# A change to a kernel

A Trainium2 kernel in Tile for eight cores. Each change is traced through the code before it is run; then its result is given, and at the end why.

## The inputs

From the reference program:

~~~python
kernel_name = 'mk_prb_d1_jaxref_r4_d49618'
~~~

The reference program's inputs, by name, type and shape, before any split over the cores:

~~~text
L0_attn_x: bfloat16 [8, 1024, 256]
L0_attn_W_in: bfloat16 [256, 512]
L0_attn_b_in: bfloat16 [512]
L0_attn_conv_w: bfloat16 [256, 1, 4]
L0_attn_conv_b: bfloat16 [256]
L0_attn_W_bc: bfloat16 [256, 32]
L0_attn_b_bc: bfloat16 [32]
L0_attn_W_dt: bfloat16 [256, 256]
L0_attn_b_dt: bfloat16 [256]
L0_attn_A_log: bfloat16 [256, 16]
L0_attn_D: bfloat16 [256]
L0_attn_W_out: bfloat16 [256, 256]
L0_attn_b_out: bfloat16 [256]
L0_attn_ln_g: bfloat16 [256]
L0_attn_ln_b: bfloat16 [256]
L0_ffn_gate_w: bfloat16 [256, 8]
L0_ffn_w1: bfloat16 [8, 256, 512]
L0_ffn_b1: bfloat16 [8, 512]
L0_ffn_ln1_g: bfloat16 [8, 512]
L0_ffn_ln1_b: bfloat16 [8, 512]
L0_ffn_w2: bfloat16 [8, 512, 256]
L0_ffn_b2: bfloat16 [8, 256]
L0_ffn_ln_g: bfloat16 [256]
L0_ffn_ln_b: bfloat16 [256]
~~~

## The kernel

This version passes the check below.

~~~python
from concourse import bass, mybir
from concourse.masks import make_identity
BF = mybir.dt.bfloat16
F32 = mybir.dt.float32
I32 = mybir.dt.int32
U32 = mybir.dt.uint32
ALU = mybir.AluOpType
ACT = mybir.ActivationFunctionType
AX = mybir.AxisListType
ENG = mybir.EngineType
EPS = 1e-5
NT = 8
NS = 23
BATCHES = [list(range(0, 6)), list(range(6, 12)), list(range(12, 18)), list(range(18, 23))]
LOOK = 14
def input_shard_spec():
    e8 = ("core_a", "core_b", "hbm")
    return {"L0_attn_x": (e8, None, None), "L0_ffn_w1": (e8, None, None), "L0_ffn_w2": (e8, None, None)}
def sync_dep(tc, a, b):
    tc.add_manual_dep(a.ins, b.ins.name, mybir.DependencyInfo(mybir.DependencyClass.Sync, mybir.DependencyReason.DATA), reason="dram rows")
def kernel(tc, ins, outs):
    nc = tc.nc
    V, S, G, T = nc.vector, nc.scalar, nc.gpsimd, nc.tensor
    dma = nc.sync.dma_start
    i_ = lambda n: ins["L0_" + n]
    with (
        tc.sbuf_pool(name="const", bufs=1) as cp,
        tc.sbuf_pool(name="work", bufs=1) as wp,
        tc.psum_pool(name="psum", bufs=1) as pp,
        tc.tile_pool(name="dram", bufs=1, space=bass.MemoryType.DRAM) as dp,
        tc.manual_schedule(engines={ENG.Activation, ENG.PE, ENG.DVE, ENG.Pool, ENG.SP}),
    ):
        banks = [pp.tile([128, 512], F32, name=f"bank{i}") for i in range(4)]
        turn = [0]
        def view(b, off, shape, dt):
            n = 1
            for d in shape[1:]:
                n *= d
            cols = n if dt == F32 else n // 2
            a = banks[b][:, off:off + cols]
            if dt != F32:
                a = a.bitcast(dt)
            if len(shape) == 3:
                a = a.rearrange("p (a b) -> p a b", a=shape[1])
            elif len(shape) == 4:
                a = a.rearrange("p (a b c) -> p a b c", a=shape[1], b=shape[2])
            return a
        def pm(shape, dt, name):
            turn[0] += 1
            return view(turn[0] % 4, 0, shape, dt)
        halves = [0]
        def ph2(shape, dt):
            halves[0] += 1
            h = halves[0] % 8
            return view(h // 2, 256 * (h % 2), shape, dt)
        def spin(n):
            for _ in range(n):
                T.matmul(banks[0][:], fill[:, 0:128], fill[:], start=True, stop=True)
        ident = cp.tile([128, 128], BF, name="ident")
        make_identity(nc, ident[:])
        eps_c = cp.tile([128, 1], F32, name="eps_c")
        V.memset(eps_c[:], EPS)
        ones = cp.tile([128, 128], BF, name="ones")
        V.memset(ones[:], 1.0)
        fill = cp.tile([128, 512], BF, name="fill")
        V.memset(fill[:], 0.0)
        spin(13)
        x_sb = cp.tile([128, NT, 256], BF, name="x_sb", tag="x_sb")
        xv = i_("attn_x")[0].rearrange("(k p) d -> p k d", p=128)
        w_in = cp.tile([128, 2, 512], BF, name="w_in")
        a_log = cp.tile([128, 2, 16], BF, name="a_log")
        dma(out=a_log[:], in_=i_("attn_A_log")[:, :].rearrange("(k p) n -> p k n", p=128))
        dma(out=x_sb[:, 0:2, :], in_=xv[:, 0:2, :])
        dma(out=x_sb[:, 2:4, :], in_=xv[:, 2:4, :])
        cw = cp.tile([128, 2, 4], BF, name="cw")
        dma(out=cw[:], in_=i_("attn_conv_w")[:, 0, :].rearrange("(k p) j -> p k j", p=128))
        dma(out=w_in[:], in_=i_("attn_W_in")[:, :].rearrange("(k p) o -> p k o", p=128))
        cv = cp.tile([128, 10], BF, name="cv")
        for nm, a, b in (("attn_b_in", 0, 4), ("attn_conv_b", 4, 6), ("attn_b_dt", 6, 8), ("attn_D", 8, 10)):
            dma(out=cv[:, a:b], in_=i_(nm)[:].rearrange("(k p) -> p k", p=128))
        dma(out=x_sb[:, 4:8, :], in_=xv[:, 4:8, :])
        gate_w = cp.tile([128, 2, 8], BF, name="gate_w")
        dma(out=gate_w[:], in_=i_("ffn_gate_w")[:, :].rearrange("(k p) o -> p k o", p=128))
        w_bc = cp.tile([128, 2, 32], BF, name="w_bc")
        dma(out=w_bc[:], in_=i_("attn_W_bc")[:, :].rearrange("(k p) o -> p k o", p=128))
        w_dt = cp.tile([128, 2, 256], BF, name="w_dt")
        dma(out=w_dt[:], in_=i_("attn_W_dt")[:, :].rearrange("(k p) o -> p k o", p=128))
        wraw = cp.tile([128, 4096], BF, name="wraw", tag="wraw")
        w1o = wraw[:, 0:1024].rearrange("p (k h) -> p k h", k=2)
        pid = nc.sync.partition_id()
        w1first = cp.tile([128, 2, 512], BF, name="w1first")
        G.memset(w1first[:], 0.0)
        dma(out=w1o[:, 0, :], in_=i_("ffn_w1")[0, 1:129, :])
        dma(out=w1o[0:127, 1, :], in_=i_("ffn_w1")[0, 129:256, :])
        dma(out=w1o[127:128, 1, :], in_=i_("ffn_b1")[bass.ds(pid, 1), :])
        dma(out=w1first[:, 0, :], in_=i_("ffn_w1")[0, 0, :].partition_broadcast(128))
        dma(out=w1first[0:127, 1, :], in_=i_("ffn_w1")[0, 0, :].partition_broadcast(127))
        w2o = wraw[:, 1024:2048].rearrange("p (k d) -> p k d", k=4)
        dma(out=w2o, in_=i_("ffn_w2")[0].rearrange("(k p) d -> p k d", p=128))
        b_bcc = cp.tile([16, 1], BF, name="b_bcc")
        dma(out=b_bcc[:], in_=i_("attn_b_bc")[16:32].unsqueeze(1))
        b_bcr = cp.tile([128, 32], BF, name="b_bcr")
        V.memset(b_bcr[:], 0.0)
        dma(out=b_bcr[0:1, :], in_=i_("attn_b_bc")[:].unsqueeze(0))
        gown = cp.tile([128, 512], BF, name="gown")
        dma(out=gown[:], in_=i_("ffn_ln1_g")[bass.ds(pid, 1), :].rearrange("o h -> (o h)").partition_broadcast(128))
        l1col = cp.tile([128, 4], BF, name="l1col")
        dma(out=l1col[:], in_=i_("ffn_ln1_b")[bass.ds(pid, 1), :].rearrange("o (j p) -> p (o j)", p=128))
        zt = cp.tile([128, 256], BF, name="zt")
        V.memset(zt[:], 0.0)
        xs_d = dp.tile([NS * 128, 256], BF, name="xs_d")
        ys_d = dp.tile([NS * 128, 256], BF, name="ys_d")
        dma(out=xs_d[:, :].rearrange("(j p) d -> p j d", p=128), in_=zt[:].unsqueeze(1).to_broadcast([128, NS, 256]))
        b2e = cp.tile([128, 256], BF, name="b2e")
        V.memset(b2e[:], 0.0)
        b_outr = cp.tile([128, 256], BF, name="b_outr")
        V.memset(b_outr[:], 0.0)
        cwf = cp.tile([128, 2, 4], F32, name="cwf")
        G.tensor_copy(cwf[:], cw[:])
        dconv = cp.tile([128, 2, 4, 128], BF, name="dconv")
        for h in range(2):
            for j in range(4):
                G.tensor_scalar(dconv[:, h, j, :], ident[:], cwf[:, h, j:j + 1], None, op0=ALU.mult)
        cvf = cp.tile([128, 10], F32, name="cvf")
        G.tensor_copy(cvf[:], cv[:])
        b_in, conv_b, b_dt, dvec = cvf[:, 0:4], cvf[:, 4:6], cvf[:, 6:8], cvf[:, 8:10]
        b_bccf = cp.tile([16, 1], F32, name="b_bccf")
        G.tensor_copy(b_bccf[:], b_bcc[:])
        xs = cp.tile([128, 2, 1027], BF, name="xs", tag="xs")
        V.memset(xs[:, :, 0:3], 0.0)
        mhalf = cp.tile([128, 8], F32, name="mhalf")
        V.memset(mhalf[:], -0.5)
        lst = cp.tile([128, 128], BF, name="lst")
        iota8 = cp.tile([128, 8], F32, name="iota8")
        iotas = cp.tile([1, NS], F32, name="iotas")
        G.affine_select(out=lst[:], in_=ones[:], compare_op=ALU.is_gt, fill=0.0, base=0, pattern=[[1, 128]], channel_multiplier=-1)
        G.iota(iota8[:], [[1, 8]], base=0, channel_multiplier=0, allow_small_or_imprecise_dtypes=True)
        G.iota(iotas[:], [[1, NS]], base=0, channel_multiplier=0, allow_small_or_imprecise_dtypes=True)
        G.tensor_tensor(w1o, w1o, w1first[:], op=ALU.subtract)
        mv = cp.tile([128, NT, 2], F32, name="mv")
        xn = cp.tile([128, NT, 257], BF, name="xn")
        V.memset(xn[:, :, 256:257], 1.0)
        xnT = cp.tile([128, 2, 1024], BF, name="xnT", tag="xnT")
        rstd0 = cp.tile([128, NT], F32, name="rstd0")
        sts = {}
        def ln_stats(k):
            sts[k] = wp.tile([128, 6], F32, name="st", bufs=4)
            V.bn_stats(sts[k][:], x_sb[:, k, :])
        def ln_aggr(k):
            V.bn_aggr(mv[:, k, :], sts[k][:])
        def ln_sqrt(c):
            S.activation(rstd0[:, c * 4:c * 4 + 4], mv[:, c * 4:c * 4 + 4, 1], ACT.Sqrt, bias=eps_c[:])
        def ln_pow(c):
            r = rstd0[:, c * 4:c * 4 + 4]
            G.tensor_scalar(r, mv[:, c * 4:c * 4 + 4, 1], EPS, None, op0=ALU.add)
            G.tensor_tensor(r, r, mhalf[:, 0:4], op=ALU.pow)
        def ln_apply(c):
            for k in range(c * 4, c * 4 + 4):
                V.tensor_scalar(xn[:, k, 0:256], x_sb[:, k, :], mv[:, k, 0:1], rstd0[:, k:k + 1], op0=ALU.subtract, op1=ALU.mult)
        def x_trans(c, kp, act):
            pt = pm([128, 2, 2, 128], BF, "pt")
            for kk in range(2):
                k = c * 4 + kp * 2 + kk
                for h in range(2):
                    T.transpose(pt[:, h, kk, :], xn[:, k, h * 128:(h + 1) * 128], ident[:])
            k0 = c * 4 + kp * 2
            o, p = xnT[:, :, k0 * 128:(k0 + 2) * 128], pt[:].rearrange("p h k t -> p h (k t)")
            S.activation(o, p, ACT.Identity) if act else V.tensor_copy(o, p)
        CS = [slice(0, 512), slice(512, 1024)]
        gate = cp.tile([128, 2, 1024], BF, name="gate")
        xc = cp.tile([128, 2, 1024], BF, name="xc")
        dt = cp.tile([128, 2, 1024], BF, name="dt")
        u = cp.tile([128, 2, 1024], BF, name="u", tag="u")
        uT = cp.tile([128, NT, 256], BF, name="uT")
        btok = cp.tile([128, NT, 16], F32, name="btok")
        cT = cp.tile([16, 1024], BF, name="cT")
        c_d = dp.tile([16, 1024], BF, name="c_d")
        cbc = {}
        def in_proj(c, o):
            p = pm([128, 512], F32, "pin")
            for k in range(2):
                T.matmul(p[:], w_in[:, k, o * 128:(o + 1) * 128], xnT[:, k, CS[c]], start=k == 0, stop=k == 1)
            return p
        def ssm_in(c, h, act):
            p = in_proj(c, h)
            o = xs[:, h, 3 + c * 512:3 + (c + 1) * 512]
            if act:
                S.activation(o, p[:], ACT.Identity, bias=b_in[:, h:h + 1])
            else:
                V.tensor_scalar(o, p[:], b_in[:, h:h + 1], None, op0=ALU.add)
        def conv(c, h):
            p = pm([128, 512], F32, "pcv")
            for j in range(4):
                T.matmul(p[:], dconv[:, h, j, :], xs[:, h, c * 512 + j:c * 512 + j + 512], start=j == 0, stop=j == 3)
            S.activation(xc[:, h, CS[c]], p[:], ACT.Silu, bias=conv_b[:, h:h + 1])
        def gate_in(c, o):
            p = in_proj(c, 2 + o)
            S.activation(gate[:, o, CS[c]], p[:], ACT.Silu, bias=b_in[:, 2 + o:3 + o])
        def c_proj(c, act):
            sl = CS[c]
            p = pm([128, 512], F32, "pct")
            for k in range(2):
                T.matmul(p[:16, :], w_bc[:, k, 16:32], xc[:, k, sl], start=k == 0, stop=k == 1)
            if act:
                S.activation(cT[:, sl], p[:16, :], ACT.Identity, bias=b_bccf[:, 0:1])
            else:
                V.tensor_scalar(cT[:, sl], p[:16, :], b_bccf[:, 0:1], None, op0=ALU.add)
            dma(out=c_d[:, sl], in_=cT[:, sl])
        def c_bcast(c, q):
            t = wp.tile([128, 4, 512], BF, name="cbc", bufs=4)
            dma(out=t[:], in_=c_d[q * 4:q * 4 + 4, CS[c]].partition_broadcast(128))
            cbc[c, q] = t
        def b_proj(c):
            pb = pm([128, 4, 16], F32, "pb")
            for k in range(4):
                tk = slice(c * 512 + k * 128, c * 512 + (k + 1) * 128)
                for kk in range(2):
                    T.matmul(pb[:, k, :], xc[:, kk, tk], w_bc[:, kk, 0:16], start=kk == 0, stop=False)
                T.matmul(pb[:, k, :], ones[:], b_bcr[:, 0:16], start=False, stop=True)
            late["pb"] = pb
            if c == 0:
                b_evac(0)
        def b_evac(c=1):
            V.tensor_copy(btok[:, c * 4:c * 4 + 4, :], late["pb"][:])
        def dt_proj(c, h):
            sl = CS[c]
            p = pm([128, 512], F32, "pdt")
            for k in range(2):
                T.matmul(p[:], w_dt[:, k, h * 128:(h + 1) * 128], xc[:, k, sl], start=k == 0, stop=k == 1)
            S.activation(dt[:, h, sl], p[:], ACT.Softplus, bias=b_dt[:, h:h + 1])
        def u_mul(c, h):
            V.tensor_tensor(u[:, h, CS[c]], dt[:, h, CS[c]], xc[:, h, CS[c]], op=ALU.mult)
        def u_trans(c, kp, act):
            pt = view(2 + kp, 0, [128, 2, 2, 128], BF)
            for h in range(2):
                for kk in range(2):
                    k = c * 4 + kp * 2 + kk
                    T.transpose(pt[:, kk, h, :], u[:, h, k * 128:(k + 1) * 128], ident[:])
            k0 = c * 4 + kp * 2
            o, p = uT[:, k0:k0 + 2, :], pt[:].rearrange("p k h t -> p k (h t)")
            S.activation(o, p, ACT.Identity) if act else V.tensor_copy(o, p)
        dD = cp.tile([128, 2, 128], BF, name="dD")
        w_out = cp.tile([128, 2, 256], BF, name="w_out")
        def bcast(name, n):
            t = cp.tile([128, n], BF, name="bc_" + name)
            dma(out=t[:], in_=i_(name)[:].partition_broadcast(128))
            return t
        late = {}
        def late_loads():
            dma(out=b2e[:8, :], in_=i_("ffn_b2")[:, :])
            dma(out=w_out[:], in_=i_("attn_W_out")[:, :].rearrange("(k p) o -> p k o", p=128))
            dma(out=b_outr[0:1, :], in_=i_("attn_b_out")[:].unsqueeze(0))
            for n in ("attn_ln_g", "attn_ln_b", "ffn_ln_g", "ffn_ln_b"):
                late[n] = bcast(n, 256)
        def expert_biases():
            b2s = cp.tile([8, 1], F32, name="b2s")
            V.tensor_reduce(b2s[:], b2e[:8], axis=AX.X, op=ALU.add)
            V.tensor_scalar(b2s[:], b2s[:], 1.0 / 256, None, op0=ALU.mult)
            V.tensor_scalar(b2e[:8], b2e[:8], b2s[:], None, op0=ALU.subtract)
        def out_weights():
            wos = cp.tile([128, 2], F32, name="wos")
            V.tensor_reduce(wos[:], w_out[:], axis=AX.X, op=ALU.add)
            V.tensor_scalar(wos[:], wos[:], 1.0 / 256, None, op0=ALU.mult)
            for k in range(2):
                V.tensor_scalar(w_out[:, k, :], w_out[:, k, :], wos[:, k:k + 1], None, op0=ALU.subtract)
        def out_bias():
            bos = cp.tile([1, 1], F32, name="bos")
            V.tensor_reduce(bos[:], b_outr[0:1, :], axis=AX.X, op=ALU.add)
            V.tensor_scalar(bos[:], bos[:], 1.0 / 256, None, op0=ALU.mult)
            V.tensor_scalar(b_outr[0:1, :], b_outr[0:1, :], bos[:, 0:1], None, op0=ALU.subtract)
        xb = x_sb
        def residual():
            beb = cp.tile([128, 256], BF, name="beb")
            V.tensor_tensor(beb[:], late["attn_ln_b"][:], late["ffn_ln_b"][:], op=ALU.add)
            late["beb"] = beb
        def residual_add(q):
            ks = slice(2 * q, 2 * q + 2)
            V.tensor_tensor(xb[:, ks, :], x_sb[:, ks, :], late["beb"][:].unsqueeze(1).to_broadcast([128, 2, 256]), op=ALU.add)
        m8 = cp.tile([128, NT, 8], F32, name="m8")
        ix = cp.tile([128, NT, 8], U32, name="ix")
        ixf = cp.tile([128, NT, 2], F32, name="ixf")
        oh = cp.tile([128, NT * 2, 8], F32, name="oh")
        ohv = oh[:].rearrange("p (k s) e -> p k s e", s=2)
        mask = cp.tile([128, 9, 8], BF, name="mask")
        mf = mask[:].rearrange("p k e -> p (k e)")
        cum = cp.tile([128, 9, 8], F32, name="cum")
        pr = cp.tile([128, NT, 2, 8], F32, name="pr")
        pos = cp.tile([128, NT, 2], U32, name="pos")
        eti = cp.tile([1, NS], I32, name="eti")
        wts = cp.tile([128, NT, 2], F32, name="wts")
        combb = cp.tile([128, NT, 8], BF, name="combb")
        combT = cp.tile([128, NT, 128], BF, name="combT")
        def route_top():
            V.memset(mask[:, 8, :], 0.0)
            for k in range(NT):
                V.max(m8[:, k, :], lg[:, k, :])
            for k in range(NT):
                V.max_index(ix[:, k, :], m8[:, k, :], lg[:, k, :])
        def route_mask():
            V.tensor_copy(ixf[:], ix[:, :, 0:2])
            V.tensor_tensor(oh[:], iota8[:].unsqueeze(1).to_broadcast([128, NT * 2, 8]), ixf[:].rearrange("p k s -> p (k s)").unsqueeze(2).to_broadcast([128, NT * 2, 8]), op=ALU.is_equal)
            V.tensor_tensor(mask[:, 0:8, :], ohv[:, :, 0, :], ohv[:, :, 1, :], op=ALU.add)
        def route_count():
            pc = pm([128, 9, 8], F32, "pc")
            pcf = pc[:].rearrange("p k e -> p (k e)")
            T.matmul(pcf, lst[:], mf, start=True, stop=False, skip_group_check=True)
            for s in range(1, 9):
                T.matmul(pcf[:, s * 8:72], ones[:], mf[:, 0:72 - s * 8], start=False, stop=s == 8, skip_group_check=True)
            V.tensor_copy(cum[:], pc[:])
        def route_pos():
            ti = cp.tile([128, 8], I32, name="ti")
            V.tensor_scalar(ti[:], cum[:, 8, :], 127.0, None, op0=ALU.add)
            V.tensor_scalar(ti[:], ti[:], 7, None, op0=ALU.logical_shift_right)
            tf = cp.tile([128, 8], F32, name="tf")
            V.tensor_copy(tf[:], ti[:])
            one8 = cp.tile([128, 8], F32, name="one8")
            V.memset(one8[:], 1.0)
            tinc = cp.tile([128, 8], F32, name="tinc")
            V.tensor_tensor_scan(tinc[:], one8[:], tf[:], 0.0, op0=ALU.mult, op1=ALU.add)
            base = cp.tile([128, 8], F32, name="base")
            V.tensor_tensor(base[:], tinc[:], tf[:], op=ALU.subtract)
            V.tensor_scalar(base[:], base[:], 128.0, None, op0=ALU.mult)
            V.tensor_tensor(cum[:, 0:8, :], cum[:, 0:8, :], base[:].unsqueeze(1).to_broadcast([128, 8, 8]), op=ALU.add)
            V.tensor_tensor(pr[:], ohv, cum[:, 0:8, :].unsqueeze(2).to_broadcast([128, 8, 2, 8]), op=ALU.mult)
            posf = cp.tile([128, NT, 2], F32, name="posf")
            V.tensor_reduce(posf[:], pr[:], axis=AX.X, op=ALU.add)
            V.tensor_copy(pos[:], posf[:])
            late["tinc"] = tinc
        def route_tiles():
            cmp = cp.tile([1, NS, 8], F32, name="cmp")
            V.tensor_tensor(cmp[:], late["tinc"][0:1, :].unsqueeze(1).to_broadcast([1, NS, 8]), iotas[:].unsqueeze(2).to_broadcast([1, NS, 8]), op=ALU.is_le)
            etf = cp.tile([1, NS], F32, name="etf")
            V.tensor_reduce(etf[:], cmp[:], axis=AX.X, op=ALU.add)
            V.tensor_scalar(eti[:], etf[:], 7.0, None, op0=ALU.min)
        def route_w1():
            V.tensor_tensor(wts[:, :, 1], m8[:, :, 1], m8[:, :, 0], op=ALU.subtract)
            S.activation(wts[:, :, 1], wts[:, :, 1], ACT.Exp)
        def route_w2():
            V.tensor_scalar(wts[:, :, 0], wts[:, :, 1], 1.0, None, op0=ALU.add)
            V.reciprocal(wts[:, :, 0], wts[:, :, 0])
            V.tensor_tensor(wts[:, :, 1], wts[:, :, 1], wts[:, :, 0], op=ALU.mult)
            V.tensor_tensor(pr[:], ohv, wts[:].unsqueeze(3).to_broadcast([128, NT, 2, 8]), op=ALU.mult)
            V.tensor_tensor(combb[:], pr[:, :, 0, :], pr[:, :, 1, :], op=ALU.add)
            V.memset(combT[:], 0.0)
        def route_comb():
            ptc = pm([128, NT, 128], BF, "ptc")
            for k in range(NT):
                T.transpose(ptc[:8, k, :], combb[:, k, :], ident[:])
            S.activation(combT[:8], ptc[:8], ACT.Identity)
        scat = []
        def scatter(k):
            for s in range(2):
                ii = G.indirect_dma_start(out=xs_d[:, :], out_offset=bass.IndirectOffsetOnAxis(ap=pos[:, k, s:s + 1], axis=0), in_=xn[:, k, 1:257], in_offset=None)
                if scat:
                    tc.declare_no_dep(ii.ins, group="scat", reason="rows are distinct")
                tc.add_to_no_dep_group("scat", ii.ins)
                scat.append(ii)
        xg = []
        def load_slots(b):
            tl = BATCHES[b]
            t = cp.tile([128, len(tl), 256], BF, name=f"xg{b}")
            ld = dma(out=t[:], in_=xs_d[tl[0] * 128:(tl[-1] + 1) * 128, :].rearrange("(j p) d -> p j d", p=128))
            for sc in scat:
                sync_dep(tc, ld, sc)
            xg.append(t)
        pay = cp.tile([128, 520 + 2048], BF, name="pay", tag="pay")
        mview = pay[:, 0:512].rearrange("p (k d) -> p k d", k=2)
        w1g = pay[:, 512:1536].rearrange("p (k h) -> p k h", k=2)
        l1f = pay[:, 1536:1544].bitcast(F32)
        w2c = pay[:, 1544:2568].rearrange("p (k d) -> p k d", k=4)
        w1c = wraw[:, 2048:3072].rearrange("p (k h) -> p k h", k=2)
        w1T = wraw[:, 3072:4096].rearrange("p (j d) -> p j d", j=4)
        rs = cp.tile([128, 8], F32, name="rs")
        sqj = wp.tile([128, 512], BF, name="sqj", bufs=1)
        def w1_sums():
            for k in range(2):
                S.activation(sqj[:], w1o[:, k, :], ACT.Identity, scale=-1.0 / 512, accum_out=rs[:, k:k + 1])
        def w2_sums():
            for k in range(4):
                S.activation(sqj[:, 0:256], w2o[:, k, :], ACT.Identity, scale=-1.0 / 256, accum_out=rs[:, 2 + k:3 + k])
        def w1_centre():
            for k in range(2):
                S.activation(w1c[:, k, :], w1o[:, k, :], ACT.Identity, bias=rs[:, k:k + 1])
        def w_fold():
            for k in range(2):
                G.tensor_tensor(w1g[:, k, :], w1c[:, k, :], gown[:], op=ALU.mult)
            G.tensor_copy(l1f, l1col[:])
        def w2_fold():
            for k in range(4):
                G.tensor_scalar(w2c[:, k, :], w2o[:, k, :], rs[:, 2 + k:3 + k], None, op0=ALU.add)
        def m_trans():
            pt = pm([128, 4, 256], BF, "pwt")
            for j in range(4):
                for k in range(2):
                    T.transpose(pt[:, j, k * 128:(k + 1) * 128], w1c[:, k, j * 128:(j + 1) * 128], ident[:])
            S.activation(w1T, pt[:], ACT.Identity)
        def m_mul():
            for k in range(2):
                p = pm([128, 256], F32, "pM")
                for j in range(4):
                    T.matmul(p[:], w1T[:, j, k * 128:(k + 1) * 128], w1T[:, j, :], start=j == 0, stop=j == 3)
                S.activation(mview[:, k, 0:256], p[:], ACT.Identity, scale=1.0 / 512)
        pg_ = {}
        def gating():
            pg = pm([128, NT, 8], F32, "pg")
            for k in range(NT):
                for kk in range(2):
                    T.matmul(pg[:, k, :], xnT[:, kk, k * 128:(k + 1) * 128], gate_w[:, kk, :], start=kk == 0, stop=kk == 1)
            pg_[0] = pg
        lg = cp.tile([128, NT, 8], F32, name="lg")
        aneg = cp.tile([128, 2, 16], F32, name="aneg")
        junk = cp.tile([128, 1], F32, name="junk")
        S.activation(aneg[:], a_log[:], ACT.Exp)
        for k in range(4):
            ln_stats(k)
        for k in range(4):
            ln_aggr(k)
        ln_sqrt(0)
        V.tensor_scalar(aneg[:], aneg[:], -1.0, None, op0=ALU.mult)
        ln_stats(4)
        V.reciprocal(rstd0[:, 0:4], rstd0[:, 0:4])
        ln_apply(0)
        x_trans(0, 0, False)
        x_trans(0, 1, True)
        for k in range(5, 8):
            ln_stats(k)
        for k in range(4, 8):
            ln_aggr(k)
        ln_sqrt(1)
        S.activation(junk[:], eps_c[:], ACT.Silu)
        spin(2)
        ssm_in(0, 0, False)
        ssm_in(0, 1, True)
        spin(1)
        V.reciprocal(rstd0[:, 4:8], rstd0[:, 4:8])
        ln_apply(1)
        conv(0, 0)
        conv(0, 1)
        x_trans(1, 0, False)
        x_trans(1, 1, False)
        gating()
        V.tensor_copy(lg[:], pg_[0][:])
        route_top()
        route_mask()
        dt_proj(0, 0)
        dt_proj(0, 1)
        c_proj(0, False)
        c_bcast(0, 0)
        b_proj(0)
        u_mul(0, 0)
        u_mul(0, 1)
        u_trans(0, 0, False)
        u_trans(0, 1, False)
        WC = ((0, 512), (512, 1544), (1544, 2568))
        walls = [dp.tile([8, 128, b - a], BF, name=f"wall{q}") for q, (a, b) in enumerate(WC)]
        gather = tc.collective(replica_groups=[list(range(8))], shared_outs=[w[:] for w in walls], sems=3)
        def w_gather(q, cc):
            cc.remote_dma_broadcast_einops(walls[q][:], pay[:, WC[q][0]:WC[q][1]], remote_sem=cc.sems[q], repeat="R p f -> S R p f")
            cc.wait_inc(cc.sems[q], 16, acquire=[walls[q][:]])
        state = {}
        def st_l1(i):
            e = nc.sync.value_load(eti[0:1, i:i + 1], min_val=0, max_val=7)
            t = wp.tile([128, 512], BF, name="wm", bufs=6)
            dma(out=t[:], in_=walls[0][bass.ds(e, 1), :, :].rearrange("o p f -> p (o f)"))
            state["e", i], state["wm", i] = e, t
        def st_l2(i):
            e = state["e", i]
            t = wp.tile([128, 2056], BF, name="wgt", bufs=4)
            dma(out=t[:, 0:1032], in_=walls[1][bass.ds(e, 1), :, :].rearrange("o p f -> p (o f)"))
            dma(out=t[:, 1032:2056], in_=walls[2][bass.ds(e, 1), :, :].rearrange("o p f -> p (o f)"))
            state["wg", i] = t
        def st_a1(i):
            b, j = i // 6, i % 6
            if j == 0:
                state["ss", b] = wp.tile([128, 6], F32, name="ss", bufs=2)
            x = xg[b][:, j, :]
            pt = view(1, 384, [128, 2, 128], BF)
            for k in range(2):
                T.transpose(pt[:, k, :], x[:, k * 128:(k + 1) * 128], ident[:])
            xt = wp.tile([128, 2, 128], BF, name="xt", bufs=3)
            if A1[i] <= 18 or 31 <= A1[i] <= 37:
                V.tensor_copy(xt[:], pt[:])
            else:
                S.activation(xt[:], pt[:], ACT.Identity)
            state["xt", i] = xt
        def st_a2(i):
            b, j = i // 6, i % 6
            wm, xt = state["wm", i], state["xt", i]
            ph = view(0, 0, [128, 256], F32)
            for k in range(2):
                T.matmul(ph[:], xt[:, k, :], wm[:, k * 256:k * 256 + 256], start=k == 0, stop=k == 1)
            state["ph", i] = ph
        def st_a3(i):
            b, j = i // 6, i % 6
            ph = state["ph", i]
            sq = wp.tile([128, 256], BF, name="sq", bufs=1)
            V.scalar_tensor_tensor(sq[:], ph[:], 1.0, xg[b][:, j, :], op0=ALU.mult, op1=ALU.mult, accum_out=state["ss", b][:, j:j + 1])
        def st_r(b, q):
            lo, hi = 3 * q, min(3 * q + 3, len(BATCHES[b]))
            if q == 0:
                state["t", b] = wp.tile([128, 6], F32, name="mt", bufs=2)
                state["r", b] = wp.tile([128, 6], F32, name="mr", bufs=2)
            t, r = state["t", b], state["r", b]
            G.tensor_scalar(t[:, lo:hi], state["ss", b][:, lo:hi], EPS, None, op0=ALU.add)
            G.tensor_tensor(r[:, lo:hi], t[:, lo:hi], mhalf[:, lo:hi], op=ALU.pow)
        def st_dg(i):
            b, j = i // 6, i % 6
            dg = wp.tile([128, 128], BF, name="dg", bufs=3)
            V.tensor_scalar(dg[:], ident[:], state["r", b][:, j:j + 1], None, op0=ALU.mult)
            state["dg", i] = dg
        def st_b(i):
            b, j = i // 6, i % 6
            dg = state["dg", i]
            x = xg[b][:, j, :]
            px = view(1, 0, [128, 2, 128], F32)
            for k in range(2):
                T.matmul(px[:, k, :], x[:, k * 128:(k + 1) * 128], dg[:], start=True, stop=True)
            xst = wp.tile([128, 2, 128], BF, name="xst", bufs=6)
            if 31 <= C1[i] <= 37:
                V.tensor_copy(xst[:], px[:])
            else:
                S.activation(xst[:], px[:], ACT.Identity)
            state["xst", i] = xst
        def st_c1(i):
            wg, xst = state["wg", i], state["xst", i]
            pt = view(2 + i % 2, 0, [128, 4, 128], F32)
            for j in range(4):
                for k in range(2):
                    T.matmul(pt[:, j, :], wg[:, k * 512 + j * 128:k * 512 + (j + 1) * 128], xst[:, k, :], start=k == 0, stop=k == 1)
            gl = wp.tile([128, 4, 128], BF, name="gl", bufs=2)
            lb = wg[:, 1024:1032].bitcast(F32)
            for j in range(4):
                S.activation(gl[:, j, :], pt[:, j, :], ACT.Gelu, bias=lb[:, j:j + 1])
            state["gl", i] = gl
        def st_c2(i):
            wg, gl = state["wg", i], state["gl", i]
            py_ = view(2 + i % 2, 0, [128, 256], F32)
            for j in range(4):
                T.matmul(py_[:], gl[:, j, :], wg[:, 1032 + j * 256:1032 + (j + 1) * 256], start=j == 0, stop=j == 3)
            state["py", i] = py_
        def st_c3(i):
            ye = wp.tile([128, 256], BF, name="ye", bufs=3)
            S.activation(ye[:], state["py", i][:], ACT.Identity)
            state["ye", i] = ye
        def st_c4(i):
            dma(out=ys_d[i * 128:(i + 1) * 128, :], in_=state["ye", i][:])
        ob = cp.tile([128, NT, 256], BF, name="ob", tag="pay")
        def pair():
            return pm([128, 2, 256], F32, "pn")
        def squares(p):
            ss = wp.tile([128, 2], F32, name="ssn", bufs=3)
            for kk in range(2):
                sq = wp.tile([128, 256], BF, name="sqn", bufs=2)
                S.activation(sq[:], p[:, kk, :], ACT.Square, scale=1.0 / 16, accum_out=ss[:, kk:kk + 1])
            return ss
        def rstd_pool(key):
            t = wp.tile([128, 2], F32, name="tn", bufs=3)
            r = wp.tile([128, 2], F32, name="rn", bufs=3)
            G.tensor_scalar(t[:], state["ss", key][:], EPS, None, op0=ALU.add)
            G.tensor_tensor(r[:], t[:], mhalf[:, 0:2], op=ALU.pow)
            state["rn", key] = r
        def rstd_act(key):
            t = wp.tile([128, 2], F32, name="tn", bufs=3)
            S.activation(t[:], state["ss", key][:], ACT.Sqrt, bias=eps_c[:])
            V.reciprocal(t[:], t[:])
            state["rn", key] = t
        def fin(key, gb, out):
            kp = key[1]
            p, r = state["pn", key], state["rn", key]
            o = wp.tile([128, 2, 256], BF, name="o", bufs=2)
            for kk in range(2):
                V.scalar_tensor_tensor(o[:, kk, :], p[:, kk, :], r[:, kk:kk + 1], late[gb][:], op0=ALU.mult, op1=ALU.mult)
            ks = slice(2 * kp, 2 * kp + 2)
            V.tensor_tensor(out[:, ks, :], xb[:, ks, :], o[:], op=ALU.add)
        def moe_get(k):
            yg_ = []
            for s in range(2):
                t = wp.tile([128, 256], BF, name="yge", bufs=8)
                G.indirect_dma_start(out=t[:], out_offset=None, in_=ys_d[:, :], in_offset=bass.IndirectOffsetOnAxis(ap=pos[:, k, s:s + 1], axis=0))
                yg_.append(t)
            state["yg", k] = yg_
        def moe_dg(k):
            for s in range(2):
                dg = wp.tile([128, 128], BF, name="dgw", bufs=6)
                S.activation(dg[:], ident[:], ACT.Identity, scale=wts[:, k, s:s + 1])
                state["dgw", k, s] = dg
        def moe_mm(kp):
            p = pair()
            T.matmul(p[:], ident[:], xn[:, 2 * kp:2 * kp + 2, 0:256], start=True, stop=False, skip_group_check=True)
            for kk in range(2):
                k = 2 * kp + kk
                T.matmul(p[:, kk, :], combT[:, k, :], b2e[:], start=False, stop=False, skip_group_check=True)
                for s in range(2):
                    T.matmul(p[:, kk, :], state["dgw", k, s][:], state["yg", k][s][:], start=False, stop=s == 1, skip_group_check=True)
            state["pn", ("mo", kp)] = p
            state["ss", ("mo", kp)] = squares(p)
        def mam_mm(kp, part=None):
            if part != 1:
                p = pair()
                state["pn", ("ma", kp)] = p
                T.matmul(p[:], ident[:], xn[:, 2 * kp:2 * kp + 2, 0:256], start=True, stop=False, skip_group_check=True)
                T.matmul(p[:], ones[:], b_outr[:].unsqueeze(1).to_broadcast([128, 2, 256]), start=False, stop=False, skip_group_check=True)
            else:
                p = state["pn", ("ma", kp)]
            for kk in range(2):
                k = 2 * kp + kk
                tk = slice(k * 128, (k + 1) * 128)
                if part != 1:
                    T.matmul(p[:, kk, :], yg[:, 0, tk], w_out[:, 0, :], start=False, stop=False, skip_group_check=True)
                if part != 0:
                    T.matmul(p[:, kk, :], yg[:, 1, tk], w_out[:, 1, :], start=False, stop=True, skip_group_check=True)
            if part != 0:
                state["ss", ("ma", kp)] = squares(p)
        steps = [(c, h, n) for c in range(2) for n in range(16) for h in range(2)]
        hend = cp.tile([128, 2, 16], F32, name="hend")
        yg = cp.tile([128, 2, 1024], BF, name="yg", tag="xnT")
        bd, dAs, pys, pbs, hss, hcs = {}, {}, {}, {}, {}, {}
        plan = {}
        def at(j, f, *a):
            plan.setdefault(j, []).append((f, a))
        def do_exp(j):
            c, h, n = steps[j]
            dA = wp.tile([128, 512], BF, name="dA", bufs=LOOK + 2)
            S.activation(dA[:], dt[:, h, CS[c]], ACT.Exp, scale=aneg[:, h, n:n + 1])
            dAs[j] = dA
        def do_bd(c, n):
            t = wp.tile([128, 4, 128], BF, name="bdiag", bufs=5)
            G.affine_select(out=t[:], in_=btok[:, c * 4:c * 4 + 4, n:n + 1].to_broadcast([128, 4, 128]), compare_op=ALU.is_equal, fill=0.0, base=0, pattern=[[0, 4], [-1, 128]], channel_multiplier=1)
            bd[c, n] = t
        def do_b(j):
            c, h, n = steps[j]
            p = pp.tile([128, 512], F32, name="bps", bufs=2)
            for k in range(4):
                T.matmul(p[:, k * 128:(k + 1) * 128], uT[:, c * 4 + k, h * 128:(h + 1) * 128], bd[c, n][:, k, :], start=True, stop=True)
            pbs[j] = p
        def do_scan(j):
            c, h, n = steps[j]
            hs = wp.tile([128, 512], BF, name="hs", bufs=6)
            V.tensor_tensor_scan(hs[:], dAs[j][:], pbs[j][:], 0.0 if c == 0 else hend[:, h, n:n + 1], op0=ALU.mult, op1=ALU.add)
            hss[j] = hs
        def do_c(j):
            c, h, n = steps[j]
            hc = wp.tile([128, 512], BF, name="hc", bufs=4)
            eng = V if j in DVEC else G
            eng.tensor_tensor(hc[:], hss[j][:], cbc[c, n // 4][:, n % 4, :], op=ALU.mult)
            hcs[j] = hc
            if c == 0:
                G.tensor_copy(hend[:, h, n:n + 1], hss[j][:, 511:512])
        def do_y(j):
            c, h, n = steps[j]
            if n == 0:
                pys[c, h] = pp.tile([128, 512], F32, name="y", bufs=2)
                T.matmul(pys[c, h][:], dD[:, h, :], xc[:, h, CS[c]], start=True, stop=False)
            py = pys[c, h]
            T.matmul(py[:], ident[:], hcs[j][:], start=False, stop=n == 15)
            if n == 15:
                w = 512 if (c, h) != (1, 1) else 256
                for q in range(0, 512, w):
                    t0 = c * 512 + q
                    V.tensor_tensor(yg[:, h, t0:t0 + w], py[:, q:q + w], gate[:, h, t0:t0 + w], op=ALU.mult)
        DVEC = set(range(0, 11)) | set(range(49, 64))
        at(0, lambda: open_gather())
        at(0, w1_sums)
        at(0, w1_centre)
        at(0, w_fold)
        at(0, lambda: w_gather(1, opened["g"]))
        at(0, route_count)
        at(0, route_pos)
        at(1, w2_sums)
        at(11, w2_fold)
        at(3, m_trans)
        at(5, m_mul)
        at(3, late_loads)
        for k in range(8):
            at((3 * k) // 2, scatter, k)
        at(10, lambda: [load_slots(b) for b in range(4)])
        at(4, route_tiles)
        at(2, c_bcast, 0, 1)
        at(4, c_bcast, 0, 2)
        at(5, c_bcast, 0, 3)
        at(4, ssm_in, 1, 0, True)
        at(5, ssm_in, 1, 1, True)
        at(6, conv, 1, 0)
        at(6, conv, 1, 1)
        at(7, c_proj, 1, True)
        at(7, gate_in, 0, 0)
        at(7, gate_in, 0, 1)
        at(8, gate_in, 1, 0)
        at(8, gate_in, 1, 1)
        at(8, b_proj, 1)
        at(8, dt_proj, 1, 0)
        at(8, dt_proj, 1, 1)
        at(9, b_evac)
        at(12, u_mul, 1, 0)
        at(13, u_mul, 1, 1)
        at(14, u_trans, 1, 0, False)
        at(15, u_trans, 1, 1, False)
        at(11, expert_biases)
        at(21, out_weights)
        at(22, out_bias)
        at(23, residual)
        for q in range(4):
            at(24 + q, residual_add, q)
        at(34, route_w1)
        at(39, route_w2)
        at(49, route_comb)
        for q in range(4):
            at((18, 22, 30, 38)[q], c_bcast, 1, q)
        WIN = {5, 6, 7, 8} | set(range(19, 31)) | set(range(37, 48))
        A1 = [13 + i for i in range(12)] + [29 + i for i in range(11)]
        C1 = [19 + i for i in range(12)] + [37 + i for i in range(11)]
        for i in range(NS):
            at(10 if i < 6 else A1[i] - 3, st_l1, i)
            at(C1[i] - 2, st_l2, i)
            at(A1[i], st_a1, i)
            at(A1[i] + 1, st_a2, i)
            at(A1[i] + 2, st_a3, i)
            at(C1[i] - 1, st_dg, i)
            at(C1[i] - 1, st_b, i)
            at(C1[i], st_c1, i)
            at(C1[i] + 1, st_c2, i)
            at(C1[i] + 1, st_c3, i)
            at(C1[i] + 2, st_c4, i)
            b, j = i // 6, i % 6
            if j % 3 == 2 or i == NS - 1:
                at(A1[i] + 2, st_r, b, j // 3)
        early = [st_dg]
        order = [st_l1, st_b, st_c2, st_c3, st_a1, st_c1, st_a3, st_a2, st_r, st_l2, st_c4, 0]
        ga, fa = "attn_ln_g", "ffn_ln_g"
        for kp in range(2):
            at(49 + kp, mam_mm, kp)
            at(50 + kp, rstd_pool, ("ma", kp))
            at(51 + kp, fin, ("ma", kp), ga, xb)
        for k in range(NT):
            at(50 + (3 * k) // 2, moe_get, k)
            at(52 + (3 * k) // 2, moe_dg, k)
        for kp in range(4):
            a = 53 + 3 * kp
            at(a, moe_mm, kp)
            at(a + 1, rstd_pool if kp < 1 else rstd_act, ("mo", kp))
            at(a + 2, fin, ("mo", kp), fa, ob if kp < 2 else xb)
        at(68, mam_mm, 2, 0)
        at(68, mam_mm, 3, 0)
        for n in range(2):
            do_bd(0, n)
        def d_diag():
            for h in range(2):
                G.tensor_scalar(dD[:, h, :], ident[:], dvec[:, h:h + 1], None, op0=ALU.mult)
        at(0, d_diag)
        opened = {}
        def open_gather():
            opened["g"] = gather.__enter__()
        def close_gather():
            gather.__exit__(None, None, None)
        at(13, lambda: w_gather(2, opened["g"]))
        at(6, lambda: w_gather(0, opened["g"]))
        at(13, close_gather)
        every = []
        def open_send():
            every.extend(cp.tile([128, 8, 512], BF, name=f"every{q}", tag="wraw" if q == 0 else f"every{q}") for q in range(4))
            opened["s"] = tc.collective(replica_groups=[list(range(8))], shared_outs=[t[:] for t in every], sems=4)
            opened["f"] = opened["s"].__enter__()
        def send(q):
            opened["f"].remote_dma_broadcast_einops(every[q][:], ob[:, 2 * q:2 * q + 2, :].rearrange("p k d -> p (k d)"), remote_sem=opened["f"].sems[q], repeat="R p f -> S p R f")
            opened["f"].wait_inc(opened["f"].sems[q], 16, acquire=[every[q][:]])
            for k in range(2):
                t0 = (2 * q + k) * 128
                dma(out=outs[0][:, t0:t0 + 128, :].rearrange("r p d -> p r d"), in_=every[q][:, :, k * 256:(k + 1) * 256])
        at(50, open_send)
        at(56, send, 0)
        at(59, send, 1)
        ne = 0
        while ne < 3:
            do_exp(ne)
            ne += 1
        do_b(0)
        for j in range(64 + 6):
            todo = sorted(plan.get(j, ()), key=lambda fa: order.index(fa[0]) if fa[0] in order else 11)
            for f, a in todo:
                if f in early:
                    f(*a)
            if j + 1 < 64:
                do_b(j + 1)
            if j < 64:
                do_scan(j)
            if 2 <= j < 66:
                do_c(j - 2)
            nb = j // 2 + 2
            if j % 2 == 0 and nb < 32:
                do_bd(nb // 16, nb % 16)
            if 4 <= j < 68:
                do_y(j - 4)
            if j < 48:
                for f, a in todo:
                    if f not in early:
                        f(*a)
            lim = 0
            while j < 64 and ne < 64 and (ne <= j + 2 or (ne < j + LOOK and lim < (2 if j < 10 else 4 if 30 < j < 50 else 3) and j not in WIN)):
                do_exp(ne)
                ne += 1
                lim += 1
            if j >= 48:
                for f, a in todo:
                    if f not in early:
                        f(*a)
        for j in range(64 + 6, 80):
            for f, a in plan.get(j, ()):
                f(*a)
        for kp in (2, 3):
            mam_mm(kp, 1)
            rstd_act(("ma", kp))
        for kp in (2, 3):
            fin(("ma", kp), ga, ob)
            send(kp)
        opened["s"].__exit__(None, None, None)
~~~

## The check

Each version is built for the chip and then run in the instruction-level simulator with its race detector on. The run must end, and the outputs must be finite and agree with the reference within bounds. A version can fail by a data race, a semaphore race, a deadlock, NaN or inf, wrong values, a read of memory that it has not written, or a refusal by the build. The simulator fills memory that was never written with NaN and refuses most reads of bytes that still belong to an earlier tile. Tile gives a tile its slot at its first write; tiles of one tag take their slots in the order in which the code first writes them, while other ready work may be reordered; a deadlock over slots is found when the kernel is built.

## Change 1, to the kernel above

~~~diff
--- before.py
+++ after.py
@@ -72,13 +72,13 @@
         dma(out=a_log[:], in_=i_("attn_A_log")[:, :].rearrange("(k p) n -> p k n", p=128))
         dma(out=x_sb[:, 0:2, :], in_=xv[:, 0:2, :])
         dma(out=x_sb[:, 2:4, :], in_=xv[:, 2:4, :])
+        dma(out=x_sb[:, 4:8, :], in_=xv[:, 4:8, :])
         cw = cp.tile([128, 2, 4], BF, name="cw")
         dma(out=cw[:], in_=i_("attn_conv_w")[:, 0, :].rearrange("(k p) j -> p k j", p=128))
         dma(out=w_in[:], in_=i_("attn_W_in")[:, :].rearrange("(k p) o -> p k o", p=128))
         cv = cp.tile([128, 10], BF, name="cv")
         for nm, a, b in (("attn_b_in", 0, 4), ("attn_conv_b", 4, 6), ("attn_b_dt", 6, 8), ("attn_D", 8, 10)):
             dma(out=cv[:, a:b], in_=i_(nm)[:].rearrange("(k p) -> p k", p=128))
-        dma(out=x_sb[:, 4:8, :], in_=xv[:, 4:8, :])
         gate_w = cp.tile([128, 2, 8], BF, name="gate_w")
         dma(out=gate_w[:], in_=i_("ffn_gate_w")[:, :].rearrange("(k p) o -> p k o", p=128))
         w_bc = cp.tile([128, 2, 32], BF, name="w_bc")
@@ -123,9 +123,8 @@
                 G.tensor_scalar(dconv[:, h, j, :], ident[:], cwf[:, h, j:j + 1], None, op0=ALU.mult)
         cvf = cp.tile([128, 10], F32, name="cvf")
         G.tensor_copy(cvf[:], cv[:])
+        G.tensor_tensor(w1o, w1o, w1first[:], op=ALU.subtract)
         b_in, conv_b, b_dt, dvec = cvf[:, 0:4], cvf[:, 4:6], cvf[:, 6:8], cvf[:, 8:10]
-        b_bccf = cp.tile([16, 1], F32, name="b_bccf")
-        G.tensor_copy(b_bccf[:], b_bcc[:])
         xs = cp.tile([128, 2, 1027], BF, name="xs", tag="xs")
         V.memset(xs[:, :, 0:3], 0.0)
         mhalf = cp.tile([128, 8], F32, name="mhalf")
@@ -136,7 +135,11 @@
         G.affine_select(out=lst[:], in_=ones[:], compare_op=ALU.is_gt, fill=0.0, base=0, pattern=[[1, 128]], channel_multiplier=-1)
         G.iota(iota8[:], [[1, 8]], base=0, channel_multiplier=0, allow_small_or_imprecise_dtypes=True)
         G.iota(iotas[:], [[1, NS]], base=0, channel_multiplier=0, allow_small_or_imprecise_dtypes=True)
-        G.tensor_tensor(w1o, w1o, w1first[:], op=ALU.subtract)
+        dD = cp.tile([128, 2, 128], BF, name="dD")
+        for h in range(2):
+            G.tensor_scalar(dD[:, h, :], ident[:], dvec[:, h:h + 1], None, op0=ALU.mult)
+        b_bccf = cp.tile([16, 1], F32, name="b_bccf")
+        G.tensor_copy(b_bccf[:], b_bcc[:])
         mv = cp.tile([128, NT, 2], F32, name="mv")
         xn = cp.tile([128, NT, 257], BF, name="xn")
         V.memset(xn[:, :, 256:257], 1.0)
@@ -239,7 +242,6 @@
             k0 = c * 4 + kp * 2
             o, p = uT[:, k0:k0 + 2, :], pt[:].rearrange("p k h t -> p k (h t)")
             S.activation(o, p, ACT.Identity) if act else V.tensor_copy(o, p)
-        dD = cp.tile([128, 2, 128], BF, name="dD")
         w_out = cp.tile([128, 2, 256], BF, name="w_out")
         def bcast(name, n):
             t = cp.tile([128, n], BF, name="bc_" + name)
@@ -307,7 +309,7 @@
             for s in range(1, 9):
                 T.matmul(pcf[:, s * 8:72], ones[:], mf[:, 0:72 - s * 8], start=False, stop=s == 8, skip_group_check=True)
             V.tensor_copy(cum[:], pc[:])
-        def route_pos():
+        def route_base():
             ti = cp.tile([128, 8], I32, name="ti")
             V.tensor_scalar(ti[:], cum[:, 8, :], 127.0, None, op0=ALU.add)
             V.tensor_scalar(ti[:], ti[:], 7, None, op0=ALU.logical_shift_right)
@@ -320,12 +322,14 @@
             base = cp.tile([128, 8], F32, name="base")
             V.tensor_tensor(base[:], tinc[:], tf[:], op=ALU.subtract)
             V.tensor_scalar(base[:], base[:], 128.0, None, op0=ALU.mult)
+            late["tinc"], late["base"] = tinc, base
+        def route_pos():
+            base = late["base"]
             V.tensor_tensor(cum[:, 0:8, :], cum[:, 0:8, :], base[:].unsqueeze(1).to_broadcast([128, 8, 8]), op=ALU.add)
             V.tensor_tensor(pr[:], ohv, cum[:, 0:8, :].unsqueeze(2).to_broadcast([128, 8, 2, 8]), op=ALU.mult)
             posf = cp.tile([128, NT, 2], F32, name="posf")
             V.tensor_reduce(posf[:], pr[:], axis=AX.X, op=ALU.add)
             V.tensor_copy(pos[:], posf[:])
-            late["tinc"] = tinc
         def route_tiles():
             cmp = cp.tile([1, NS, 8], F32, name="cmp")
             V.tensor_tensor(cmp[:], late["tinc"][0:1, :].unsqueeze(1).to_broadcast([1, NS, 8]), iotas[:].unsqueeze(2).to_broadcast([1, NS, 8]), op=ALU.is_le)
@@ -368,26 +372,25 @@
         w1g = pay[:, 512:1536].rearrange("p (k h) -> p k h", k=2)
         l1f = pay[:, 1536:1544].bitcast(F32)
         w2c = pay[:, 1544:2568].rearrange("p (k d) -> p k d", k=4)
-        w1c = wraw[:, 2048:3072].rearrange("p (k h) -> p k h", k=2)
-        w1T = wraw[:, 3072:4096].rearrange("p (j d) -> p j d", j=4)
+        w1c = wraw[:, 3072:4096].rearrange("p (k h) -> p k h", k=2)
+        w1T = wraw[:, 2048:3072].rearrange("p (j d) -> p j d", j=4)
         rs = cp.tile([128, 8], F32, name="rs")
         sqj = wp.tile([128, 512], BF, name="sqj", bufs=1)
-        def w1_sums():
-            for k in range(2):
-                S.activation(sqj[:], w1o[:, k, :], ACT.Identity, scale=-1.0 / 512, accum_out=rs[:, k:k + 1])
+        def w1_centre():
+            V.tensor_reduce(rs[:, 0:2], w1o, axis=AX.X, op=ALU.add)
+            V.tensor_scalar(rs[:, 0:2], rs[:, 0:2], 1.0 / 512, None, op0=ALU.mult)
+            for k in range(2):
+                V.tensor_scalar(w1c[:, k, :], w1o[:, k, :], rs[:, k:k + 1], None, op0=ALU.subtract)
         def w2_sums():
             for k in range(4):
                 S.activation(sqj[:, 0:256], w2o[:, k, :], ACT.Identity, scale=-1.0 / 256, accum_out=rs[:, 2 + k:3 + k])
-        def w1_centre():
-            for k in range(2):
-                S.activation(w1c[:, k, :], w1o[:, k, :], ACT.Identity, bias=rs[:, k:k + 1])
         def w_fold():
             for k in range(2):
                 G.tensor_tensor(w1g[:, k, :], w1c[:, k, :], gown[:], op=ALU.mult)
             G.tensor_copy(l1f, l1col[:])
         def w2_fold():
             for k in range(4):
-                G.tensor_scalar(w2c[:, k, :], w2o[:, k, :], rs[:, 2 + k:3 + k], None, op0=ALU.add)
+                V.tensor_scalar(w2c[:, k, :], w2o[:, k, :], rs[:, 2 + k:3 + k], None, op0=ALU.add)
         def m_trans():
             pt = pm([128, 4, 256], BF, "pwt")
             for j in range(4):
@@ -417,23 +420,23 @@
             ln_aggr(k)
         ln_sqrt(0)
         V.tensor_scalar(aneg[:], aneg[:], -1.0, None, op0=ALU.mult)
-        ln_stats(4)
         V.reciprocal(rstd0[:, 0:4], rstd0[:, 0:4])
         ln_apply(0)
         x_trans(0, 0, False)
         x_trans(0, 1, True)
-        for k in range(5, 8):
+        for k in range(4, 8):
             ln_stats(k)
         for k in range(4, 8):
             ln_aggr(k)
         ln_sqrt(1)
-        S.activation(junk[:], eps_c[:], ACT.Silu)
         spin(2)
         ssm_in(0, 0, False)
         ssm_in(0, 1, True)
+        S.activation(junk[:], eps_c[:], ACT.Silu)
         spin(1)
         V.reciprocal(rstd0[:, 4:8], rstd0[:, 4:8])
         ln_apply(1)
+        w1_centre()
         conv(0, 0)
         conv(0, 1)
         x_trans(1, 0, False)
@@ -447,10 +450,13 @@
         c_proj(0, False)
         c_bcast(0, 0)
         b_proj(0)
+        route_count()
+        route_base()
         u_mul(0, 0)
         u_mul(0, 1)
         u_trans(0, 0, False)
         u_trans(0, 1, False)
+        route_pos()
         WC = ((0, 512), (512, 1544), (1544, 2568))
         walls = [dp.tile([8, 128, b - a], BF, name=f"wall{q}") for q, (a, b) in enumerate(WC)]
         gather = tc.collective(replica_groups=[list(range(8))], shared_outs=[w[:] for w in walls], sems=3)
@@ -660,19 +666,15 @@
                     V.tensor_tensor(yg[:, h, t0:t0 + w], py[:, q:q + w], gate[:, h, t0:t0 + w], op=ALU.mult)
         DVEC = set(range(0, 11)) | set(range(49, 64))
         at(0, lambda: open_gather())
-        at(0, w1_sums)
-        at(0, w1_centre)
         at(0, w_fold)
         at(0, lambda: w_gather(1, opened["g"]))
-        at(0, route_count)
-        at(0, route_pos)
         at(1, w2_sums)
-        at(11, w2_fold)
-        at(3, m_trans)
-        at(5, m_mul)
+        at(14, w2_fold)
+        at(1, m_trans)
+        at(2, m_mul)
         at(3, late_loads)
         for k in range(8):
-            at((3 * k) // 2, scatter, k)
+            at((4 * k) // 3, scatter, k)
         at(10, lambda: [load_slots(b) for b in range(4)])
         at(4, route_tiles)
         at(2, c_bcast, 0, 1)
@@ -690,7 +692,7 @@
         at(8, b_proj, 1)
         at(8, dt_proj, 1, 0)
         at(8, dt_proj, 1, 1)
-        at(9, b_evac)
+        at(11, b_evac)
         at(12, u_mul, 1, 0)
         at(13, u_mul, 1, 1)
         at(14, u_trans, 1, 0, False)
@@ -724,7 +726,7 @@
             b, j = i // 6, i % 6
             if j % 3 == 2 or i == NS - 1:
                 at(A1[i] + 2, st_r, b, j // 3)
-        early = [st_dg]
+        early = [st_a3, st_dg]
         order = [st_l1, st_b, st_c2, st_c3, st_a1, st_c1, st_a3, st_a2, st_r, st_l2, st_c4, 0]
         ga, fa = "attn_ln_g", "ffn_ln_g"
         for kp in range(2):
@@ -743,17 +745,13 @@
         at(68, mam_mm, 3, 0)
         for n in range(2):
             do_bd(0, n)
-        def d_diag():
-            for h in range(2):
-                G.tensor_scalar(dD[:, h, :], ident[:], dvec[:, h:h + 1], None, op0=ALU.mult)
-        at(0, d_diag)
         opened = {}
         def open_gather():
             opened["g"] = gather.__enter__()
         def close_gather():
             gather.__exit__(None, None, None)
         at(13, lambda: w_gather(2, opened["g"]))
-        at(6, lambda: w_gather(0, opened["g"]))
+        at(4, lambda: w_gather(0, opened["g"]))
         at(13, close_gather)
         every = []
         def open_send():
~~~

### Trace

1. The diff, hunk by hunk.
 - The load of `x_sb[:, 4:8, :]` moves up the SP queue.
 - `G.tensor_tensor(w1o, w1o, w1first[:], ...)` moves earlier on Pool; `b_bccf` moves later.
 - `dD` is created and written in the prologue; `d_diag` goes.
 - `route_pos` splits into `route_base` and `route_pos`, handing `base` over through `late`.
 - `w1c` and `w1T` swap halves of `wraw[:, 2048:4096]`.
 - `w1_sums` goes; `w1_centre` becomes four DVE instructions on `rs[:, 0:2]`.
 - `w2_fold` goes from Pool to DVE and from trip 11 to trip 14.
 - `ln_stats(4)` and the Silu warm-up move.
 - `w1_centre`, `route_count`, `route_base` and `route_pos` are called in the prologue.
 - `m_trans` goes from 3 to 1, `m_mul` from 5 to 2, `scatter` to `(4 * k) // 3`, `b_evac` from 9 to 11, `w_gather(0)` from 6 to 4.
 - `st_a3` joins `early`.

2. Prologue moves. Is anything read before it is written? `dD` needs `ident` and `dvec`, a view of `cvf`. `G.tensor_copy(cvf[:], cv[:])` stands above both. The four `cv` loads stand above that. `b_bccf` is still written before `c_proj(0, False)` reads it. `w1o` is loaded in three pieces (partitions 0 to 127 of k=0, 0 to 126 and 127 of k=1), all above the subtraction, and `w1first` is memset and then loaded. Closed.

3. `w1_centre` on DVE. Before, the sums carried scale -1/512 and were added as a bias. Now `rs[:, 0:2]` is the sum times 1/512 and is subtracted, so the value is the same. The reduce reads bf16 `[128, 2, 512]` and writes fp32 `[128, 2]`. The scalar is an fp32 `[128, 1]` operand. `w2_sums` writes `rs[:, 2:6]`, which is disjoint. Its call stands after the definition and after the subtraction of `w1first`. Closed.

4. Swapped halves. `w1c` is elements 3072 to 4095 and `w1T` 2048 to 3071; each is 1024 elements, and `w1o` and `w2o` stop at 2048. No overlap. `m_trans` at trip 1 reads `w1c` and writes `w1T`; `m_mul` at trip 2 reads `w1T` and writes `pay[:, 0:512]`. `w_gather(0)` at trip 4 sends `pay[:, 0:512]`, two trips later. Closed for column group 0.

5. Routing. `route_count` needs `mf`: `route_top` clears `mask[:, 8, :]` and `route_mask` writes 0 to 7, both called earlier. `late["base"]` and `late["tinc"]` are set in `route_base`, called before `route_pos` and before `route_tiles` at trip 4. `scatter` runs at trips 0, 1, 2, 4, 5, 6, 8, 9, the last before `load_slots` at 10, so all 16 entries of `scat` exist when the loads take their dependencies. Closed.

6. `b_evac` at 11. Could another producer take the bank of `late["pb"]` first? After `b_proj(1)` at trip 8 come two `dt_proj` calls, which advance `turn` by two, so they use two other banks of the four. The next user of `banks` is `st_a1(0)` at 13, after 11. The first reader of `btok[:, 4:8]` is `do_bd` with nb = 16, at j = 28. Closed.

7. `st_a3` early. For i=0: `st_a2` sets `state["ph", 0]` at 14 and `st_a3` runs at 15 before the rest of the trip, so before `st_a2(1)` rewrites bank 0. For i=12, `st_a1` at 29 creates `state["ss", 2]`, `st_a2` follows at 30 and `st_a3` at 31. For i=22, `A1` is 39 and `st_a3` runs at 41. `st_r` is still later in its trip. Closed.

8. `w2_fold` at 14. Who writes `pay[:, 1544:2568]`, and before which read? `w2c = pay[:, 1544:2568]`, and the only write is `V.tensor_scalar(w2c[:, k, :], ...)` in `w2_fold`. `WC[2]` is `(1544, 2568)`, exactly that range. The reader is `at(13, lambda: w_gather(2, opened["g"]))`, which broadcasts `pay[:, WC[2][0]:WC[2][1]]`. The diff leaves that line at 13 and sets `at(14, w2_fold)`. The old order was 11, then 13.

9. Does anything sort it back? `todo` is built per `j`, and the trips run in increasing `j`, so no `order` entry or `early` flag crosses trips. At j=13 the send is issued, then `close_gather`. At j=14 the four writes of 256 columns each are traced. A dependency derived from the traced accesses can only make the later write wait for the earlier read; it cannot make the send wait for a write not yet traced.

10. Does an earlier writer cover those columns? `mview` writes 0 to 511, `w1g` 512 to 1535 and `l1f` 1536 to 1543. `ob`, on the same tag, comes after `pay`. Hence 1024 elements (2048 bytes) per partition of a freshly created tile are read with no write before them. The receiving `walls[2]` feeds `st_l2` into `t[:, 1032:2056]`, then the matmuls of `st_c2`, so the bytes reach the output.

11. DVE legality of the moved fold: bf16 SBUF input, fp32 `[128, 1]` scalar, bf16 SBUF output; nothing is refused there. Its write after the send is a write-after-read that Tile orders from tracked accesses, so a race is not the first fault.

12. Weighing: the send at trip 13 reads never-written bytes on every schedule, since Tile orders the fold's write after the send's read. The NaN fill could surface downstream in `st_c2`, which makes E the near alternative, but the unwritten read comes first. No deadlock or refusal stands ahead of it. The forecast is a read of `pay[:, 1544:2568]` before its write.

Verdict before the run: it reads memory that it has not written, or goes out of bounds (chance of passing: 3 in 100).

### Result

The version read memory that it had not written, or went out of bounds.

~~~text
concourse.bass_interp.WorkerFailure: Worker process crashed during simulation: 1 (exit code 1), 2 (exit code 1), 3 (exit code 1), 4 (exit code 1), 5 (exit code 1), 6 (exit code 1), 8 (exit code 1)
Worker 1 raised RuntimeError: Attempt to read data for sbuf tensor pay_240 (id: 61) accessed memory that's uninitialized
(The other workers' errors are in this exception's `raised`, and on stderr.)
~~~

## Trying a fix

Steps 8 to 10 found this fault. Worker 1's message names `pay_240` (id 61), the tile `pay`, as uninitialized. `at(14, w2_fold)` set it off. The fold must precede `w_gather(2)` at trip 13; moving only the fold keeps the send and its collective's close in place.

~~~diff
--- before.py
+++ after.py
@@ -670,5 +670,5 @@
         at(0, lambda: w_gather(1, opened["g"]))
         at(1, w2_sums)
-        at(14, w2_fold)
+        at(12, w2_fold)
         at(1, m_trans)
         at(2, m_mul)
~~~

At trip 12 the four DVE writes fill columns 1544 to 2567 of `pay` before the send at 13 reads them, and `w2_sums` at trip 1 has already filled `rs[:, 2:6]`. The fold stays on DVE and takes no new tile or bank. What remains is a second fault hidden by the first, in the moved routing or the early `st_a3`; their producers still precede their readers, so that risk is small. Chance of passing: 93 in 100.

The patched version passed the check.

The run confirms that with `at(12, w2_fold)` the patched version passes; the other hunks were tested only together, and it was not run on a chip. The patch cures the fault: the send now depends on the fold's writes. The fold stays on DVE, one trip later than in the passing kernel, and gives up two trips of the change's delay. By the code, moving both the group 2 send and `close_gather` to 14 would also put the fold before the send, since `at(14, w2_fold)` is planned first.

## Why change 1 failed

A push with `repeat=` reads the sender's own `pay`, and its dependencies come from the writes traced before it. A later fold can be made to wait for that read, but cannot supply its data. The rule comes from the code's trip order and the message. Before the change, the fold at 11 wrote columns 1544 to 2567 before the send at 13 read them.

On a chip (not run) the code settles harm: `walls[2]` would carry bytes that are not the folded weights into `st_c2`.

The trace in hindsight. The forecast of the trace was right. Steps 8 to 10 decided it and hold. The result settles step 12's choice: the unwritten read was reported, before any NaN downstream. Recounted and standing: scatter trips 0, 1, 2, 4, 5, 6, 8, 9; `do_bd` with nb = 16 at j = 28; `st_a3(22)` at 41; 1024 columns, 2048 bytes. The patched version passed, so the forecast of the try held too, and no second fault showed behind the first.

To carry over. When a change moves a buffer's writer later or one of its readers earlier, check that every read of the same bytes, sends included, is still traced after the write that supplies them. Where both fall in one trip, check the order that the sort within the trip gives them.
